# A change to a kernel

A Trainium2 kernel in raw Bass. Each change is traced through the code before it is run; then its result is given, and at the end why.

## The inputs

From the reference program:

~~~python
kernel_name = 'mk_seq_preln_d2_jaxref_r8_4d438c'
~~~

The reference program's inputs, by name, type and shape:

~~~text
L0_attn_query: float32 [8, 256, 256]
L0_attn_key: float32 [2, 256, 256]
L0_attn_value: float32 [2, 256, 256]
L0_attn_Wqkv: float32 [768, 256]
L0_attn_Wproj: float32 [256, 256]
L0_attn_bproj: float32 [256]
L0_ffn_select_weight: float32 [8, 256, 8]
L0_ffn_select_mean_diff: float32 [8, 256]
L0_ffn_imp_center: float32 [8]
L0_ffn_imp_slope: float32 [8]
L0_ffn_lora_update: float32 [8, 256, 8]
L0_ffn_lora_degen: float32 [8, 256, 8]
L0_ffn_bias_w: float32 [8, 256]
L0_ffn_debias_w: float32 [8, 256]
L1_attn_Wq: float32 [16, 256, 16]
L1_attn_bq: float32 [16, 16]
L1_attn_Wk: float32 [4, 256, 16]
L1_attn_bk: float32 [4, 16]
L1_attn_Wv: float32 [4, 256, 16]
L1_attn_bv: float32 [4, 16]
L1_ffn_router_w: float32 [32, 256]
L1_ffn_expert_bias: float32 [32]
L1_ffn_gate_w: float32 [32, 128, 256]
L1_ffn_up_w: float32 [32, 128, 256]
L1_ffn_down_w: float32 [32, 256, 128]
L1_ffn_shared_gate_w: float32 [128, 256]
L1_ffn_shared_up_w: float32 [128, 256]
L1_ffn_shared_down_w: float32 [256, 128]
~~~

## The kernel

This version passes the check below. Parts that the changes do not touch are left out, as marked.

~~~python
from contextlib import ExitStack
import numpy as np
import concourse.bass as bass
from concourse import mybir
ALU = mybir.AluOpType
ACT = mybir.ActivationFunctionType
AX = mybir.AxisListType
F32 = mybir.dt.float32
BF16 = mybir.dt.bfloat16
I32 = mybir.dt.int32
U32 = mybir.dt.uint32
P = 128
SEQS, SEQ, D = 8, 256, 256
TOKENS = SEQS * SEQ
TILES = TOKENS // P
KD = D // P
HEADS, HD = 16, 16
GROUPS = 4
CHUNK = 512
CHUNKS = TOKENS // CHUNK
CT = CHUNK // P
# ... lines 22 to 34 left out
EXPERTS, INNER, TOPK = 32, 128, 4
XW = D + TOPK
TAG = 16384.0
MASKED = -1.0e30
BLOCKS = -(-(TOKENS * TOPK + EXPERTS * (P - 1)) // P)
BLOCKS += -BLOCKS % 4
FEWEST = TOKENS * TOPK // P // 4
EW = 2 * KD * INNER + D
# ... lines 43 to 48 stand in the diff
JOB_BANKS = 8
SLOTS, RESTS = 8, 4
def front_jobs():
    jobs = [(0, "T0"), (0, "T1")]
    for c in range(CHUNKS):
# ... lines 54 to 62 left out
def wave(tick, order):
    return [(stage, tick - WAVE.index(stage)) for stage in order if 0 <= tick - WAVE.index(stage) < CHUNKS]
# ... lines 65 to 83 left out
    first = count + LEAD[layer]
# ... lines 85 to 93 left out
def ended(b):
    return [j for j, (first, size) in enumerate(BATCHES) if first + size - 1 == b]
# ... lines 96 to 121 left out
def two_block_kernel(nc, x_in, wqkv0, wproj, bproj, wffn, debias, wdown, center, slope,
                     wqkv1, bq1, bk1, bv1, router, ebias, wexp_in, out):
    ctx = ExitStack()
    with ctx:
        def sb(name, shape, dt=F32):
            return ctx.enter_context(nc.sbuf_tensor(name, shape, dt))
        def sem(name):
            return ctx.enter_context(nc.semaphore(name))
        def cut(whole, start, size, shape=None, **axes):
            part = whole[:, start:start + size]
            return part.rearrange(shape, **axes) if shape else part
        STACK_C = HEADS * CHUNK
        X_AT, ONE_AT, LAND = 0, TILES * D, 3 * STACK_C
        NORMS_AT, SPLITS_AT = LAND, LAND + TILES * D
# ... lines 136 to 138 left out
        END_AT = V_AT + TILES * HEADS * VW
        V1_AT = CTX_AT + TILES * XW
        arena = sb("arena", [P, END_AT])
# ... lines 142 to 178 left out
        ident = sb("ident", [P, P])
# ... lines 180 to 198 left out
        v = [cut(arena, V_AT, TILES * HEADS * VW, "p (t h w) -> p t h w", t=TILES, h=HEADS),
             cut(arena, V1_AT, TILES * GROUPS * VW, "p (t h w) -> p t h w", t=TILES, h=GROUPS)]
        PARTS_AT = NORMS_AT + 8 * CT * D
        parts = part_slots((PARTS_AT, PARTS_AT + HALF_PARTS + RESTS_SIZE))
        rest = cut(arena, PARTS_AT + HALF_PARTS, RESTS_SIZE, "p (s t) -> p s t", s=RESTS)
# ... lines 204 to 206 left out
        xn4 = cut(arena, CTX_AT, TILES * XW, "p (t d) -> p t d", t=TILES)
        exps = cut(arena, RING_AT_F, P_RING * 2 * SEQ)
        P_WIDTH = (2 * SEQ, SEQ + P)
        p_ring = [cut(exps, 0, P_RING * width, "p (r t) -> p r t", r=P_RING) for width in P_WIDTH]
        work = cut(exps, 0, TILES * TOPK * EXPERTS, "p (t k e) -> p t k e", t=TILES, k=TOPK)
        SMALL = ONE_AT + (EXPERTS - 2) * EW
        most = max(size for _, size in BATCHES) * QT * EXPERTS
        lg, soft, ex, ln = (cut(arena, SMALL + i * most, most, tile_expert, t=most // EXPERTS) for i in range(4))
        sbi = cut(arena, SMALL + 2 * most, most, tile_expert, t=most // EXPERTS)
        slots_e = cut(arena, SMALL + 3 * most, most, tile_expert, t=most // EXPERTS)
        grow = cut(arena, SMALL + 4 * most, most, tile_expert, t=most // EXPERTS)
        part = cut(arena, SMALL + 4 * most, most * TOPK, "p (t k e) -> p t k e", t=most // EXPERTS, k=TOPK)
# ... lines 219 to 225 left out
        rowbuf = cut(arena, ROW_AT, QT * D + 2 * GATE)
        pvs = cut(pvs_all, 0, ROUNDS * SEQ, "p (g q) -> p g q", g=ROUNDS)
        att = cut(rowbuf, 0, QT * D, "p (q d) -> p q d", q=QT)
        ctx_rows = cut(arena, CTX_AT, TILES * D, "p (t d) -> p t d", t=TILES)
        ctx0 = cut(arena, CTX_AT, TILES * D, "p (j q h d) -> p j q h d", j=SEQS, q=QT, h=HEADS)
# ... lines 231 to 237 left out
        mhalf = sb("mhalf", [P, CT])
# ... lines 239 to 243 left out
        pick = cut(arena, PICK_F, TILES * TOPK * EXPERTS, "p (t k e) -> p t k e", t=TILES, k=TOPK)
        sco = cut(arena, PICK_F + TOPK * te, te, tile_expert, t=TILES)
        trash = cut(arena, PICK_F + TOPK * te + te, BLOCKS)
        sg, su, se, sh = (cut(attn_w, i * CHUNK, CHUNK) for i in range(4))
        wsh = cut(exps, P_RING * P_WIDTH[1], EW)
        tagb, pad, valid = (cut(exps, 4 * CHUNK + i * BLOCKS, BLOCKS) for i in range(3))
        after = cut(arena, SMALL, EXPERTS * EXPERTS, "p (e f) -> p e f", e=EXPERTS)
        experts = cut(arena, ONE_AT, EXPERTS * EW)
        mT = [cut(pvs_all, i * CHUNK, CHUNK)[0:MW, :] for i in range(2)]
        xb = cut(pvs_all, 0, 4 * XW, "p (b d) -> p b d", b=4)
        wr = sb("wr", [P, KD, EXPERTS])
        ebb = sb("ebb", [P, EXPERTS])
        iota32 = sb("iota32", [P, EXPERTS])
        iota_p = sb("iota_p", [P, 1])
        tok4 = sb("tok4", [P, TILES, TOPK])
        tag4 = sb("tag4", [P, 4, TOPK])
        near = sb("near", [P, 4])
        spare = sb("spare", [P, 1])
        goes = sb("goes", [P, 4], U32)
        vec = sb("vec", [P, 12])
        ZERO = 2 * D
        zero = sb("zero", [P, ZERO])
        before = sb("before", [P, P], BF16)
        onesb = sb("onesb", [P, P], BF16)
        m8 = cut(ffn_w, 0, TILES * 8, "p (t e) -> p t e", t=TILES)
        i8 = cut(ffn_w, TILES * 8, TILES * 8).bitcast(U32).rearrange("p (t e) -> p t e", t=TILES)
        pk = [sb(f"pk{i}", [P, TILES, TOPK]) for i in range(2)]
        pk8 = sb("pk8", [P, most // EXPERTS, 8])
        picked = m8[:, :, 0:TOPK]
        ps = [sb(f"ps{i}", [P, TILES]) for i in range(2)]
        chosen = cut(products, 0, te // 2).bitcast(BF16).rearrange(tile_expert, t=TILES)
        cnt = [cut(wd_all, i * EXPERTS, EXPERTS) for i in range(6)]
        cnti = [cut(bpb, i * EXPERTS, EXPERTS).bitcast(I32) for i in range(2)]
        slot = cut(bpb, 2 * EXPERTS, TILES * TOPK).bitcast(U32).rearrange("p (t k) -> p t k", t=TILES)
        eb_i = sb("eb_i", [1, BLOCKS], I32)
# ... lines 279 to 284 stand in the diff
        pair_bank = [cut(banks, 1024 * i, 1024) for i in range(2)]
        st_bank, pv_bank = bank[4:7], bank[7]
        scratch = [nc.dram_tensor(f"parts_dram{n}", [CHUNKS, PARTS, c, CHUNK], BF16, kind="Internal").ap()
                   for n, c in ((0, 2 * D), (1, D + GROUPS * HD))]
        xs = nc.dram_tensor("rows_by_expert", [EXPERTS * TOKENS, XW], F32, kind="Internal").ap()
        ys = nc.dram_tensor("results_by_rank", [TOKENS * TOPK + BLOCKS * P, D], F32, kind="Internal").ap()
# ... lines 291 to 351 left out
        slots_read = sem("slots_read")
        tables_made = sem("tables_made")
        counts_ready = sem("counts_ready")
        values_made = sem("values_made")
        spread_ready = sem("spread_ready")
        dest_read = sem("dest_read")
        dest_near = sem("dest_near")
        dest_ready = sem("dest_ready")
        block_passed = sem("block_passed")
        logits_ready = sem("logits_ready")
        chosen_ready = sem("chosen_ready")
        ranks_ready = sem("ranks_ready")
        slots_ready = sem("slots_ready")
        blocks_ready = sem("blocks_ready")
        scattered = sem("scattered")
        moe_step = sem("moe_step")
        sgu_ready = sem("sgu_ready")
# ... lines 369 to 377 left out
        gu_clipped = sem("gu_clipped")
# ... lines 379 to 381 left out
        hidT_copied = sem("hidT_copied")
        hid_ready = sem("hid_ready")
        y_ready = sem("y_ready")
        yb_copied = sem("yb_copied")
        y_stored = [sem(f"y_stored{i}") for i in range(4)]
# ... lines 387 to 392 stand in the diff
        def xs_rows(first):
            return xs[bass.ds(first, P), :]
        def block_trips(eng):
            eng.wait_ge(blocks_ready, 1)
            return eng.value_load(trips_i[0:1, 1:2], min_val=0, max_val=BLOCKS // 4 - FEWEST) + FEWEST
        def wide(row, n):
            return row.broadcast_to([P, n])
# ... lines 400 to 435 left out
        def mid_bank(job):
            return bank[(job - len(JOBS1)) % JOB_BANKS]
        def load_results(eng, k, first, size, landed):
            rows = ys[k * TOKENS:(k + 1) * TOKENS, :].rearrange("(p t) d -> p t d", t=TILES)
            eng.dma_start(yg[:, k, first:first + size, :], rows[:, first:first + size, :]).then_inc(landed, 16)
        def wait_gathered(eng, k, t):
            if k:
                eng.wait_ge(rank_gathered[k - 1], 32)
# ... lines 444 to 450 stand in the diff
            at = slice(first * QT, first * QT + n)
            s0, y, t = soft[:, 0:n, :], ex[:, 0:n, :], grow[:, 0:n, :]
            step(eng.tensor_scalar(y.bitcast(I32), s0.bitcast(I32), -0.5, float(0x5F3759DF), ALU.mult, ALU.add))
            for twice, once in ((-10 / 3, 5.0), (-640 / 27, 20480 / 81)):
                step(eng.tensor_tensor(t, s0, y, ALU.mult))
                step(eng.tensor_tensor(t, t, y, ALU.mult))
                step(eng.scalar_tensor_tensor(out=t, in0=t, scalar=twice, in1=t, op0=ALU.add, op1=ALU.mult))
                step(eng.scalar_tensor_tensor(out=y, in0=t, scalar=once, in1=y, op0=ALU.add, op1=ALU.mult))
# ... lines 459 to 462 left out
        def _(sp):
            xr = x_in.rearrange("(t p) d -> p t d", p=P)
            for c in range(CHUNKS):
                at = slice(c * CT, (c + 1) * CT)
                sp.dma_start(x_first[:, at, :], xr[:, at, :]).then_inc(chunk_loaded[c], 16)
                if c == 0:
                    sp.dma_start(w0[:, :, :], halves(wqkv0)).then_inc(qkv_loaded, 16)
            for dst, src in WEIGHTS:
                sp.dma_start(dst, src).then_inc(weights_loaded, 16)
            def place_ones(c):
                rows = cut(arena, c * STACK_C + STACK_C // 2, STACK_C // 2)
                sp.dma_start(rows.bitcast(BF16)[STACK:ROWS, :].rearrange("p (a b) -> p a b", b=P),
                             onesb[0:2, :].unsqueeze(1).broadcast_to([2, STACK_C // P, P])).then_inc(ones_placed if c + 1 < CHUNKS else last_ones, 16)
            sp.wait_ge(constants_made, CONSTANTS)
            for c in range(CHUNKS - 1):
                place_ones(c)
            def save_front(c):
                for j in range(4 * c, 4 * c + 4):
                    sp.wait_ge(low_ready[0], j + 1)
                    sp.dma_start(scratch[0][c, :, j % 4 * P:(j % 4 + 1) * P, :].rearrange("a r t -> r a t"),
                                 parts0[j % SLOTS]).then_inc(saved[0][j % SLOTS], 16)
            def stack_front(c):
                wait_saved(sp, 0, range(4 * c, 4 * c + 4))
                stack_chunk(sp, 0, c)
# ... lines 487 to 495 left out
            sp.wait_ge(st_ready[0], CS * HEADS)
            sp.dma_start(x[:, :, :], xr).then_inc(x_loaded, 16)
            sp.dma_start(xs.rearrange("(e r) c -> r e c", e=EXPERTS)[0:P, :, :],
                         zero[:, 0:XW].unsqueeze(1).broadcast_to([P, EXPERTS, XW])).then_inc(xs_cleared, 16)
            def save_middle(c):
                for j in range(3 * c, 3 * c + 3):
                    kind = SPLIT1[j][1]
                    row = (0, P, D)[("Q0", "Q1", "K0").index(kind)]
                    rows = GROUPS * HD if kind == "K0" else P
                    sp.wait_ge(low_ready[1], j + 1)
                    sp.dma_start(scratch[1][c, :, row:row + rows, :].rearrange("a r t -> r a t"),
                                 parts[j % SLOTS][0:rows]).then_inc(saved[1][j % SLOTS], 16)
            def stack_middle(c):
                wait_saved(sp, 1, range(3 * c, 3 * c + 3))
                stack_chunk(sp, 1, c)
# ... lines 511 to 516 left out
            wait_maxima(sp, 1, 0)
            stack_middle(2)
            stack_middle(3)
            sp.dma_start(wsh, wexp_in[:, EXPERTS, :]).then_inc(shared_loaded, 16)
            def stack_maxima(b):
                sp.wait_ge(negT_copied[1], b + 1)
                for half in range(2):
                    rows = slice(STACK + half, STACK + half + 1)
                    dst = qs[1][b // CS][rows, :, b % CS * SEQ:(b % CS + 1) * SEQ]
                    sp.dma_start(dst, negT[half * HEADS:(half + 1) * HEADS, :]).then_inc(neg_by_sp, 16)
            def load_experts(first, last):
                sp.dma_start(experts[:, first * EW:last * EW].rearrange("p (e w) -> p e w", w=EW),
                             wexp_in[:, first:last, :]).then_inc(experts_loaded, 16)
            load_experts(27, 30)
            for b in range(SEQS):
                if b >= POOL_NEGS:
                    stack_maxima(b)
                if b in (2, 4, 6):
                    sp.wait_ge(st_ready[1], b * HEADS)
                    wait_maxima(sp, 1, b)
# ... lines 537 to 544 left out
            sp.wait_ge(divided[1], SEQS * QT)
            load_experts(16, 22)
            load_experts(25, 27)
            sp.wait_ge(values_made, 1)
            load_experts(30, EXPERTS)
            trips = block_trips(sp)
            sp.wait_ge(scattered, TILES * TOPK * 16)
            def starts_of(first, size):
                return nc.values_load_multi_w_load_instructions(
                    start_i[0:1, first:first + size] if isinstance(first, int) else start_i[0:1, bass.ds(first, size)],
                    engines=[mybir.EngineType.SP], min_val=0, max_val=EXPERTS * TOKENS - P,
                    skip_runtime_bounds_check_because="a block's first row lies in its expert's rows")[1]
            def load_block(start, b, q, again):
                if again:
                    sp.wait_ge(dest_read, b - 3)
                sp.dma_start(xb[:, q, :], xs_rows(start)).then_inc(xb_loaded[q], 16)
            starts = starts_of(0, 8)
            for b in range(8):
                load_block(starts[b], b, b % 4, b >= 4)
            with sp.Fori(2, trips) as i:
                starts = starts_of(4 * i, 4)
                for j in range(4):
                    load_block(starts[j], 4 * i + j, j, True)
            sp.wait_ge(blocks_ready, 2)
            for n, k in enumerate(range(TOPK - 1, 0, -1)):
                at = TOPK - 1 + n
                stored = sp.value_load(passes_i[0:1, at:at + 1], min_val=(n + 1) * TOKENS // P * 4, max_val=BLOCKS * 4)
                for q in range(4):
                    sp.wait_ge(y_stored[q], stored)
                for first in range(0, TILES, TILES // 2):
# ... lines 575 to 581 stand in the diff
                sp.wait_ge(y_added, added(0, t + 1))
                sp.dma_start(outr[:, t:t + 2, :], x[:, t:t + 2, :]).then_inc(out_done, 16)
            sp.wait_ge(out_done, TILES // 2 * 16)
        @block.gpsimd
        def _(pool):
            pool.memset(ident[:, :], 0.0).then_inc(pool_step, 1)
# ... lines 588 to 591 left out
            pool.memset(mhalf[:, :], -0.5).then_inc(constants_made, 1)
            pool.memset(zero[:, :], 0.0).then_inc(constants_made, 1)
            pool.memset(pk8[:, :, :], -1.0).then_inc(constants_made, 1)
            pool.iota(iota32[:, :], [[1, EXPERTS]], base=0, channel_multiplier=0,
# ... lines 596 to 601 left out
            pool.affine_select(out=ident[:, :], in_=ident[:, :], compare_op=ALU.not_equal, fill=1.0, base=0,
# ... lines 603 to 610 left out
            pool.tensor_copy(identb[:, :], ident[:, :]).then_inc(constants_made, 1)
            for j in range(len(SPLIT0)):
                i = j % SLOTS
                pool.wait_ge(mid_ready[0], j + 1)
                pool.tensor_tensor(parts0[i][:, 2, :], rest0[:, j % RESTS, :], parts0[i][:, 1, :], ALU.subtract
# ... lines 616 to 626 left out
            pool.tensor_tensor(x[:, :, :], x[:, :, :], bpb[:, :].unsqueeze(1).broadcast_to([P, TILES, D]), ALU.add
# ... lines 628 to 630 left out
            def scale(stage, c):
                i = NORM_STAGES.index((stage, c))
                at = slice(c * CT, (c + 1) * CT)
                pool.wait_ge(var_ready[1], i + 1)
                pool.tensor_tensor(rstd[:, at], var[:, at], mhalf[:, :], ALU.pow).then_inc(pool_norm, 1)
                pool.wait_ge(pool_norm, i + 1)
                pool.tensor_tensor(shift[:, at], nmean[:, at], rstd[:, at], ALU.mult).then_inc(norm_ready, 1)
            def low(c):
                for kind in ("Q0", "Q1", "K0"):
# ... lines 640 to 645 left out
                    pool.tensor_tensor(parts[i][0:rows, 2, :], rest[0:rows, j % RESTS, :], parts[i][0:rows, 1, :],
                                       ALU.subtract).then_inc(low_ready[1], 1)
                pool.wait_ge(low_ready[1], j + 1)
            for tick in range(TICKS):
                for stage, c in wave(tick, "FBH"):
                    if stage == "H":
                        low(c)
                    else:
                        scale(stage, c)
# ... lines 655 to 657 left out
            pool.iota(tok4[:, :, :].rearrange("p t k -> p (t k)"), [[1, TILES], [TOKENS, TOPK]], base=0,
                      channel_multiplier=TILES, allow_small_or_imprecise_dtypes=True).then_inc(tables_made, 1)
            pool.iota(trash, [[P, BLOCKS]], base=TOKENS * TOPK, channel_multiplier=1,
                      allow_small_or_imprecise_dtypes=True).then_inc(tables_made, 1)
            def scale_rows(b):
                at = slice(b * QT, (b + 1) * QT)
                pool.wait_ge(rows_var, b + 1)
                pool.tensor_tensor(rstd[:, at], var[:, at], mhalf[:, 0:QT], ALU.pow).then_inc(rows_root, 1)
                pool.wait_ge(rows_root, b + 1)
                pool.tensor_tensor(shift[:, at], nmean[:, at], rstd[:, at], ALU.mult).then_inc(rows_scaled, 1)
            def scatter(j, start, end):
                pool.wait_ge(slots_ready, j + 1)
                for n in range(start, end):
                    t, k = divmod(BATCHES[j][0] * QT * TOPK + n, TOPK)
# ... lines 672 to 692 left out
            scatter(1, 5, 13)
            scale_rows(6)
            scatter(1, 13, 16)
            scatter(2, 0, 5)
            scale_rows(7)
            scatter(2, 5, 16)
            scatter(3, 0, 8)
            scatter(4, 0, 8)
            pool.tensor_tensor(spare[:, :], mhalf[:, 0:1], mhalf[:, 0:1], ALU.mult).then_inc(block_passed, 1)
            with pool.Fori(0, block_trips(pool)) as i:
                for j in range(4):
                    pool.wait_ge(dest_ready, 4 * i + j + 1)
                    pool.wait_ge(yb_copied, 4 * i + j + 1)
                    pool.wait_ge(block_passed, 4 * i + j + 1)
                    pool.tensor_tensor(spare[:, :], mhalf[:, 0:1], mhalf[:, 0:1], ALU.mult).then_inc(block_passed, 1)
                    pool.indirect_dma_start(ys, bass.IndirectOffsetOnAxis(ap=goes[:, j:j + 1], axis=0),
                                            yb[j], None).then_inc(y_stored[j], 16)
        @block.scalar
        def _(act):
            def front():
                def middle(j):
                    i = j % SLOTS
                    job = JOBS0.index(SPLIT0[j])
                    act.wait_ge(front_done, before_job(job + 1, "QKV"))
                    act.activation(parts0[i][:, 1, :], rest0[:, j % RESTS, :], ACT.Copy).then_inc(mid_ready[0], 1)
# ... lines 718 to 723 left out
                for job, (c, kind) in enumerate(JOBS0):
                    src = bank[job % JOB_BANKS]
                    if kind == "V1" and c + 2 < CHUNKS:
                        deviation(c + 2)
                    if kind[0] == "T":
                        act.wait_ge(job_ready[0], job + 1)
                        act.activation(xnT0[:, c % 2, int(kind[1]), :], src, ACT.Copy).then_inc(front_turned, 1)
                    elif kind[0] in "QK":
                        j = SPLIT0.index((c, kind))
# ... lines 733 to 736 left out
                        act.activation(parts0[i][:, 0, :], src, ACT.Copy).then_inc(hi_ready[0], 1)
# ... lines 738 to 741 left out
            def turn_copy(c, kind, dst):
                job = JOBS1.index((c, kind))
                act.wait_ge(job_ready[1], job + 1)
                act.activation(dst, mid_bank(job)[0:dst.shape[0], :], ACT.Copy).then_inc(mid_turned, 1)
            def normalize(stage, c, dst, ready):
                act.wait_ge(norm_ready, NORM_STAGES.index((stage, c)) + 1)
# ... lines 748 to 751 left out
                for t in range(CT):
                    n = c * CT + t
                    act.activation(dst[:, t, :], x[:, n, :], ACT.Identity, bias=shift[:, n:n + 1],
                                   scale=rstd[:, n:n + 1]).then_inc(ready, 1)
# ... lines 756 to 762 left out
            def gate_exp(c):
                act.wait_ge(logit_ready, c + 1)
                act.activation(sc[c % 2][1][:, :, :], sc[c % 2][0][:, :, :], ACT.Exp, scale=-1.0
# ... lines 766 to 782 left out
            def middle(c):
                for kind in ("Q0", "Q1", "K0"):
                    j = SPLIT1.index((c, kind))
                    rows = GROUPS * HD if kind == "K0" else P
                    act.wait_ge(mid_done, done_upto(JOBS1.index((c, kind))))
                    act.activation(parts[j % SLOTS][0:rows, 1, :], rest[0:rows, j % RESTS, :],
                                   ACT.Copy).then_inc(mid_ready[1], 1)
            def copy_maxima(n, b):
# ... lines 791 to 793 left out
                act.activation(negT[:, :], st_bank[RING_AT[n]["m", b, 0] % 3][0:2 * HEADS, 0:SEQ // 2].bitcast(BF16),
                               ACT.Copy).then_inc(negT_copied[n], 1)
# ... lines 796 to 802 left out
            def normalize_row(b, q):
                t = b * QT + q
                act.wait_ge(rows_scaled, b + 1)
                act.activation(xn4[:, t, 0:D], x[:, t, :], ACT.Identity, bias=shift[:, t:t + 1],
                               scale=rstd[:, t:t + 1]).then_inc(rows_ready, 1)
# ... lines 808 to 812 left out
            def shared_tanh(c):
                act.wait_ge(sgu_clipped, c + 1)
                act.activation(se, sg, ACT.Tanh, scale=0.5).then_inc(stanh_ready, 1)
# ... lines 816 to 821 left out
            def attention(n):
                copy_maxima(n, 0)
                for b in range(SEQS):
                    for s in range(HEADS):
# ... lines 826 to 829 left out
                        act.activation(p_ring[n][:, i % P_RING, :], st_bank[RING_AT[n]["s", b, s] % 3][:, 0:P_WIDTH[n]], ACT.Exp,
                                       scale=HD ** -0.5).then_inc(exp_ready[n], 1)
# ... lines 832 to 878 left out
            def copy_xbT(b, p):
                act.wait_ge(xb_turned, b + 1)
                act.activation(xbT[:, p, :, :].rearrange("p k t -> p (k t)"), bank[p][:, 0:D], ACT.Copy
                               ).then_inc(xbT_copied, 1)
            def gate_tanh(b, p):
                act.wait_ge(gu_clipped, b + 1)
                act.activation(ge[:, p, :], gu[:, p, 0, :], ACT.Tanh, scale=0.5).then_inc(ge_ready, 1)
            def store_y(b, p, q, stored):
                act.wait_ge(y_ready, b + 1)
                if stored is not None:
                    act.wait_ge(y_stored[q], stored)
                act.activation(yb[q], bank[6 + p][:, 0:D], ACT.Copy).then_inc(yb_copied, 1)
            def copy_hidT(b, p, again):
# ... lines 892 to 894 left out
                act.activation(hidT[:, p, :], bank[4 + p][:, 0:P], ACT.Copy).then_inc(hidT_copied, 1)
            def act_step(s, p, q, first=8, stored=None):
# ... lines 897 to 899 left out
                if first >= 4:
                    store_y(s - 4, p, q, stored)
# ... lines 902 to 905 left out
            trips = block_trips(act)
            with act.Fori(2, trips) as i:
                for j in range(4):
                    act_step(4 * i + j, j % 2, j, stored=(i - 1) * 16)
            end = trips * 4
            copy_hidT(end - 3, 1, True)
            store_y(end - 4, 0, 0, (trips - 1) * 16)
            gate_tanh(end - 1, 1)
            copy_hidT(end - 2, 0, True)
            store_y(end - 3, 1, 1, (trips - 1) * 16)
# ... lines 916 to 925 stand in the diff
            pe.wait_ge(qkv_loaded, 16)
            def front():
                for job, (c, kind) in enumerate(JOBS0):
                    b = bank[job % JOB_BANKS]
                    old = job - JOB_BANKS
# ... lines 931 to 936 left out
                    if kind[0] == "T":
                        pe.wait_ge(xn_ready, (c + 1) * CT)
                        for t in range(CT):
                            ins = pe.transpose(b[:, t * P:(t + 1) * P], xn0[:, t, m * P:(m + 1) * P], ident[:, :])
# ... lines 941 to 954 left out
            def middle_bank(c, kind):
                job = JOBS1.index((c, kind))
# ... lines 957 to 963 left out
            def turn(c, kind, rows, size=P):
                dst = middle_bank(c, kind)
                at = int(kind[2]) * P
                for t in range(CT):
                    ins = pe.transpose(dst[0:size, t * P:(t + 1) * P], rows[:, t, at:at + size], ident[:, :])
                ins.then_inc(job_ready[1], 1)
            def wait_turned(c, kind):
                pe.wait_ge(mid_turned, turned_upto(JOBS1.index((c, kind))))
# ... lines 972 to 1265 left out
            pe.wait_ge(sdown_added, TOKENS // CHUNK * 2)
            def turn_block(i, q):
                p = q % 2
                pe.wait_ge(xb_loaded[q], (i + 1) * 16)
                for k in range(KD):
                    ins = pe.transpose(bank[p][:, k * P:(k + 1) * P], xb[:, q, k * P:(k + 1) * P], ident[:, :])
                ins.then_inc(xb_turned, 1)
            def experts_of(first):
                return nc.values_load_multi_w_load_instructions(
                    eb_i[0:1, bass.ds(first, 8)], engines=[mybir.EngineType.PE], min_val=0, max_val=EXPERTS - 1,
                    skip_runtime_bounds_check_because="the vector engine clamps every entry to the last expert")[1]
            def gate_up(b, e, p):
                pe.wait_ge(xbT_copied, b + 1)
                for k in range(KD):
                    ins = pe.matmul(bank[2 + p][:, 0:2 * INNER], xbT[:, p, k, :],
# ... lines 1281 to 1283 left out
            def turn_hidden(b, p):
                pe.wait_ge(hid_ready, b + 1)
                pe.transpose(bank[4 + p][:, 0:P], hid[:, p, :], ident[:, :]).then_inc(hid_turned, 1)
            def down(b, e, p):
                pe.wait_ge(hidT_copied, b + 1)
                pe.matmul(bank[6 + p][:, 0:D], hidT[:, p, :], experts[:, bass.ds(e * EW + 2 * KD * INNER, D)],
# ... lines 1290 to 1312 left out
            trips = block_trips(pe)
            with pe.Fori(2, trips - 1) as i:
                four_blocks(i, True)
            four_blocks(trips - 1, False)
            end = trips * 4
            e = experts_of(end - 8)
            gate_up(end - 1, e[7], 1)
            finish_step(end, e, 8, 0)
# ... lines 1321 to 1326 stand in the diff
            steps = [0, 0]
            def step(n, ins):
                steps[n] += 1
                ins.then_inc(dve_step[n], 1)
                dve.wait_ge(dve_step[n], steps[n])
            def front_norm(c):
# ... lines 1333 to 1341 left out
                dve.tensor_scalar(var[:, at], mv[:, at, 1], EPS, None, ALU.add).then_inc(var_ready[0], 1)
                dve.wait_ge(sd_ready, c + 1)
                step(0, dve.reciprocal(rstd[:, at], sd[:, at]))
                if c:
                    dve.wait_ge(job_ready[0], JOBS0.index((c - 1, "T1")) + 1)
                for t in tiles:
                    dve.tensor_scalar(xn0[:, t - c * CT, :], x_first[:, t, :], mv[:, t, 0:1], rstd[:, t:t + 1],
                                      ALU.subtract, ALU.mult).then_inc(xn_ready, 1)
            def front():
                front_norm(0)
                front_norm(1)
                for job, (c, kind) in enumerate(JOBS0):
                    b = bank[job % JOB_BANKS]
                    if kind[0] in "QK":
                        j = SPLIT0.index((c, kind))
# ... lines 1357 to 1359 left out
                        dve.tensor_tensor(rest0[:, j % RESTS, :], b, parts0[j % SLOTS][:, 0, :], ALU.subtract
# ... lines 1361 to 1368 left out
            def add_pairs(c, kinds):
                for i, kind in enumerate(kinds):
                    job = JOBS1.index((c, kind))
                    rows = x[:, c * CT + 2 * i:c * CT + 2 * i + 2, :]
                    dve.wait_ge(job_ready[1], job + 1)
                    dve.tensor_tensor(rows, rows, mid_bank(job).rearrange("p (t d) -> p t d", t=2), ALU.add
                                      ).then_inc(mid_done, 1)
            def statistics(c, last):
                at = slice(c * CT, (c + 1) * CT)
                dve.wait_ge(mid_done, done_upto(JOBS1.index((c, last))))
# ... lines 1379 to 1394 left out
            def gate(c):
# ... lines 1396 to 1403 left out
                dve.wait_ge(mid_done, done_upto(JOBS1.index((c, "SL1"))))
# ... lines 1405 to 1457 left out
            def then(ins):
                moe_steps[0] += 1
                ins.then_inc(moe_step, 1)
                dve.wait_ge(moe_step, moe_steps[0])
            def shared_clip(c):
# ... lines 1463 to 1467 left out
                dve.tensor_scalar(sg, bank[up][:, :], CLAMP, -CLAMP, ALU.min, ALU.max)
                dve.tensor_scalar(su, bank[up + 1][:, :], CLAMP, -CLAMP, ALU.min, ALU.max).then_inc(sgu_clipped, 1)
            def shared_hidden(c):
                dve.wait_ge(sgu_clipped, c + 1)
                then(dve.scalar_tensor_tensor(out=su, in0=sg, scalar=0.5, in1=su, op0=ALU.mult, op1=ALU.mult))
# ... lines 1473 to 1475 left out
                dve.scalar_tensor_tensor(out=sh, in0=se, scalar=1.0, in1=su, op0=ALU.add, op1=ALU.mult
                                         ).then_inc(shid_ready, 1)
            def shared_add(c):
                for j in range(2):
                    dve.wait_ge(sdown_ready, 2 * c + j + 1)
                    xt = x[:, c * CT + 2 * j:c * CT + 2 * j + 2, :]
                    dve.tensor_tensor(xt, xt, bank[2 * (c % 2) + j][:, :].rearrange("p (t d) -> p t d", t=2), ALU.add
                                      ).then_inc(sdown_added, 1)
            rows, blocks, upto, over, these = (cnt[i] for i in range(5))
            def count_blocks():
                ee = [P, EXPERTS, EXPERTS]
                dve.wait_ge(counts_ready, 1)
                then(dve.tensor_copy(rows[:, :], bank[7][:, 0:EXPERTS]))
                then(dve.tensor_scalar(cnti[0][:, :], rows[:, :], float(P - 1), None, ALU.add))
                then(dve.tensor_scalar(cnti[1][:, :], cnti[0][:, :], P.bit_length() - 1, None, ALU.logical_shift_right))
                then(dve.tensor_copy(blocks[:, :], cnti[1][:, :]))
                then(dve.tensor_tensor(after, iota32[:, :].unsqueeze(2).broadcast_to(ee),
                                       iota32[:, :].unsqueeze(1).broadcast_to(ee), ALU.is_ge))
                then(dve.tensor_tensor(after, after, blocks[:, :].unsqueeze(1).broadcast_to(ee), ALU.mult))
                then(dve.tensor_reduce(upto[:, :], after, AX.X, ALU.add))
                start, expert, fresh, end_row, nth, lead, total, raw, live = (vec[:, i:i + 1] for i in range(9))
                then(dve.tensor_scalar(over[:, :], upto[:, :], iota_p[:, 0:1], None, ALU.is_le))
                dve.tensor_reduce(raw, over[:, :], AX.X, ALU.add)
                then(dve.tensor_tensor(these[:, :], over[:, :], blocks[:, :], ALU.mult))
                then(dve.tensor_reduce(nth, these[:, :], AX.X, ALU.add))
                then(dve.tensor_scalar(expert, raw, float(EXPERTS - 1), None, ALU.min))
                then(dve.tensor_scalar(over[:, :], iota32[:, :], expert, None, ALU.is_equal))
                then(dve.tensor_tensor(these[:, :], over[:, :], rows[:, :], ALU.mult))
                then(dve.tensor_reduce(total, these[:, :], AX.X, ALU.add))
                then(dve.tensor_tensor(nth, iota_p[:, 0:1], nth, ALU.subtract))
                then(dve.tensor_scalar(nth, nth, float(P), None, ALU.mult))
                then(dve.tensor_scalar(lead, total, float(-P), 0.0, ALU.add, ALU.max))
                then(dve.tensor_tensor(lead, lead, nth, ALU.min))
                then(dve.tensor_tensor(live, upto[:, EXPERTS - 1:EXPERTS], iota_p[:, 0:1], ALU.is_gt))
                dve.tensor_tensor(fresh, nth, lead, ALU.subtract)
                then(dve.tensor_tensor(end_row, total, lead, ALU.subtract))
                then(dve.tensor_tensor(end_row, end_row, live, ALU.mult))
                dve.scalar_tensor_tensor(out=start, in0=expert, scalar=float(TOKENS), in1=lead, op0=ALU.mult, op1=ALU.add
                                         ).then_inc(values_made, 1)
            def place_blocks():
                dve.wait_ge(spread_ready, 1)
                starts, owners, froms, ends = (bank[6][:, i * P:i * P + BLOCKS] for i in range(4))
# ... lines 1518 to 1520 left out
                then(dve.tensor_scalar(valid, froms, iota_p[:, 0:1], None, ALU.is_le))
                then(dve.scalar_tensor_tensor(out=valid, in0=ends, scalar=iota_p[:, 0:1], in1=valid,
                                              op0=ALU.is_gt, op1=ALU.mult))
                then(dve.scalar_tensor_tensor(out=pad, in0=valid, scalar=0.0, in1=trash, op0=ALU.is_equal, op1=ALU.mult))
                then(dve.tensor_scalar(trips_i[:, 0:1], upto[0:1, EXPERTS - 1:EXPERTS], float(3 - 4 * FEWEST), None, ALU.add))
                dve.tensor_scalar(trips_i[:, 1:2], trips_i[:, 0:1], 2, None, ALU.logical_shift_right).then_inc(blocks_ready, 1)
                lowest = EXPERTS - TOPK
                then(dve.tensor_scalar(passes_i[:, 0:TOPK - 1], upto[0:1, lowest:EXPERTS - 1], 3.0, None, ALU.add))
                dve.tensor_scalar(passes_i[:, TOPK - 1:], passes_i[:, 0:TOPK - 1], 2, 4, ALU.logical_shift_right,
                                  ALU.logical_shift_left).then_inc(blocks_ready, 1)
            def pair(n, b, k):
                count = b * len(PAIRS[n]) + k
                src = pair_bank[count % 2]
                dve.wait_ge(unit_ready[n], count + 1)
                (qt, h0, nh, nk), (_, h1, _, _) = PAIRS[n][k]
                if n == 0:
                    out = mx[b % 2][:, :, h0:h0 + nh]
# ... lines 1538 to 1542 left out
                if k == len(PAIRS[n]) - 1:
# ... lines 1544 to 1547 left out
                    dve.scalar_tensor_tensor(out=neg[:, :, 1, :], in0=mx[b % 2][:, :, :], scalar=-1.0, in1=neg[:, :, 0, :],
                                             op0=ALU.mult, op1=ALU.subtract).then_inc(neg_ready[n], 1)
            def row_statistics(b):
# ... lines 1551 to 1557 left out
                dve.tensor_scalar(var[:, at], mv[:, at, 1], EPS, None, ALU.add)
# ... lines 1559 to 1566 left out
            def add_soft(j):
                n = BATCHES[j][1] * QT
                dve.wait_ge(soft_ready, j + 1)
                step(1, dve.scalar_tensor_tensor(out=soft[:, 0:n, :], in0=lg[:, 0:n, :], scalar=0.0, in1=ln[:, 0:n, :],
                                                 op0=ALU.max, op1=ALU.add))
                root_of(dve, lambda ins: step(1, ins), j)
            def top_four(j):
# ... lines 1574 to 1576 left out
                step(1, dve.tensor_tensor(sbi[:, 0:n, :], sco[:, t0:t0 + n, :],
                                          ebb[:, :].unsqueeze(1).broadcast_to([P, n, EXPERTS]), ALU.add))
# ... lines 1579 to 1584 left out
                step(1, dve.tensor_copy(pk8[:, 0:n, 0:TOPK], i8[:, t0:t0 + n, 0:TOPK]))
# ... lines 1586 to 1588 left out
            def pick_four(j):
# ... lines 1590 to 1595 left out
                with nc.allow_low_precision("sums of four zeros and ones"):
                    dve.tensor_reduce(chosen[:, at, :], pick[:, at, :, :].rearrange("p t k e -> p t e k"),
                                      AX.X, ALU.add).then_inc(chosen_ready, 1)
# ... lines 1599 to 1602 left out
            def find_slots(j):
# ... lines 1604 to 1617 left out
                dve.tensor_copy(slot[:, at, :], pk[1][:, at, :]).then_inc(slots_ready, 1)
# ... lines 1619 to 1692 left out
            for k in range(KD):
# ... lines 1694 to 1697 left out
                ins = dve.tensor_tensor(prod[:, k, NSEL * SELW + NSEL:FW].rearrange("p (n s) -> p n s", s=LORA),
                                        upd_w[:, k], wdb[:, k].unsqueeze(2).broadcast_to([P, NSEL, LORA]), ALU.mult)
            ins.then_inc(products_made, 1)
            dve.wait_ge(job_ready[1], JOBS1.index((0, "CN0")) + 1)
            dve.tensor_copy(constb[:, :], mid_bank(JOBS1.index((0, "CN0")))[:, 0:FW]).then_inc(mid_done, 1)
# ... lines 1703 to 1724 left out
            def clip(b, p):
                dve.wait_ge(gu_ready, b + 1)
                dve.tensor_scalar(gu[:, p, :, :].rearrange("p g i -> p (g i)"), bank[2 + p][:, 0:2 * INNER],
                                  CLAMP, -CLAMP, ALU.min, ALU.max).then_inc(gu_clipped, 1)
            def product(b, p):
                dve.wait_ge(gu_clipped, b + 1)
                dve.scalar_tensor_tensor(out=gu[:, p, 1, :], in0=gu[:, p, 0, :], scalar=0.5, in1=gu[:, p, 1, :],
                                         op0=ALU.mult, op1=ALU.mult).then_inc(hid_step, 1)
            def hidden(b, p, again):
# ... lines 1734 to 1737 left out
                dve.scalar_tensor_tensor(out=hid[:, p, :], in0=ge[:, p, :], scalar=1.0, in1=gu[:, p, 1, :],
                                         op0=ALU.add, op1=ALU.mult).then_inc(hid_ready, 1)
            def read_tags(b, q):
                dve.wait_ge(xb_turned, b + 1)
                dve.tensor_tensor(tag4[:, q, :], xb[:, q, D:XW], tagb[:, bass.ds(b, 1)].broadcast_to([P, TOPK]),
                                  ALU.subtract).then_inc(dest_read, 1)
            def find_nearest(b, q):
                dve.wait_ge(dest_read, b + 1)
                dve.tensor_reduce(near[:, q:q + 1], tag4[:, q, :], AX.X, ALU.min, apply_absolute_value=True
                                  ).then_inc(dest_near, 1)
            def find_rows(b, q, stored):
                dve.wait_ge(dest_near, b + 1)
                if stored is not None:
                    dve.wait_ge(y_stored[q], stored)
                dve.scalar_tensor_tensor(out=goes[:, q:q + 1], in0=near[:, q:q + 1], scalar=float(TOKENS * TOPK - 1),
                                         in1=pad[:, bass.ds(b, 1)], op0=ALU.min, op1=ALU.max).then_inc(dest_ready, 1)
            def dve_step_moe(s, p, q, first=8, stored=None):
                clip(s - 1, 1 - p)
                product(s - 1, 1 - p)
                read_tags(s - 1, (q - 1) % 4)
                if first >= 4:
                    find_nearest(s - 4, q)
                hidden(s - 1, 1 - p, first >= 3)
                if first >= 4:
                    find_rows(s - 4, q, stored)
            def score_product(first, last):
                at = slice(first, last)
                then(dve.tensor_tensor(work[:, at, :, :], pick[:, at, :, :],
                                       sco[:, at, :].unsqueeze(2).broadcast_to([P, last - first, TOPK, EXPERTS]), ALU.mult))
                then(dve.tensor_reduce(pk[0][:, at, :], work[:, at, :, :], AX.X, ALU.add))
            dve.wait_ge(experts_loaded, 16 * 9)
            for b in range(1, 8):
                dve_step_moe(b, b % 2, b % 4, b)
                if 3 * (b - 1) < TILES:
                    score_product(3 * (b - 1), min(3 * b, TILES))
            then(dve.tensor_reduce(ps[0][:, :], pk[0][:, :, :], AX.X, ALU.add))
            then(dve.tensor_scalar(ps[1][:, :], ps[0][:, :], 1e-20, None, ALU.add))
            then(dve.reciprocal(ps[0][:, :], ps[1][:, :]))
            dve.tensor_tensor(pk[1][:, :, :], pk[0][:, :, :],
                              ps[0][:, :].unsqueeze(2).broadcast_to([P, TILES, TOPK]), ALU.mult).then_inc(weights_made, 1)
            trips = block_trips(dve)
            with dve.Fori(2, trips) as i:
                for j in range(4):
                    dve_step_moe(4 * i + j, j % 2, j, stored=(i - 1) * 16)
            end = trips * 4
            dve_step_moe(end, 0, 0, stored=(trips - 1) * 16)
            for j in range(1, 4):
                find_nearest(end - 4 + j, j)
                find_rows(end - 4 + j, j, (trips - 1) * 16)
# ... lines 1787 to 1798 stand in the diff
    qkv = a["L0_attn_Wqkv"].reshape(HEADS, 3, HD, D)
    qkv = np.concatenate([qkv[:, 0].transpose(2, 1, 0).reshape(D, D), qkv[:, 1].transpose(2, 1, 0).reshape(D, D),
                          qkv[:, 2].transpose(2, 0, 1).reshape(D, D)], axis=1)
    def by_dim(w):
        return w.transpose(1, 2, 0).reshape(w.shape[1], -1)
# ... lines 1804 to 1816 left out
    return [a["L0_attn_query"].reshape(TOKENS, D), qkv, a["L0_attn_Wproj"].T, a["L0_attn_bproj"].reshape(1, D),
# ... lines 1818 to 1821 left out
def kernel(**inputs):
# ... lines 1823 to 1826 left out
    for n, a in enumerate(_layout(inputs)):
# ... lines 1828 to 1830 left out
    args.append(nc.dram_tensor("out", (TOKENS, D), F32, kind="ExternalOutput").ap())
# ... lines 1832 to 1835 left out
~~~

## The check

Each version is built for the chip and then run in the instruction-level simulator with its race detector on. The run must end, and the outputs must be finite and agree with the reference within bounds. A version can fail by a data race, a semaphore race, a deadlock, NaN or inf, wrong values, a read of memory that it has not written, or a refusal by the build. The simulator fills memory that was never written with NaN and refuses most reads of bytes that still belong to an earlier tile.

## Change 1, to the kernel above

~~~diff
--- before.py
+++ after.py
@@ -43,6 +43,8 @@
 CLAMP = 7.0
 LAST_PARTS = 4
 PART = TILES // LAST_PARTS
+PE_TILES = tuple(range(1, TILES, 2))
+DVE_TILES = tuple(range(0, TILES, 2))
 P_RING = 8
 ROUND = 4
 ROUNDS = HEADS // ROUND
@@ -279,6 +281,7 @@
         start_i = sb("start_i", [1, BLOCKS], I32)
         trips_i = sb("trips_i", [1, 2], I32)
         passes_i = sb("passes_i", [1, 2 * (TOPK - 1)], I32)
+        spread_w = cut(arena, SPLITS_AT, TOPK * len(PE_TILES) * P, "p (k i q) -> p k i q", k=TOPK, i=len(PE_TILES))
         yg = cut(arena, ONE_AT, TOPK * TILES * D, "p (k t d) -> p k t d", k=TOPK, t=TILES)
         banks = ctx.enter_context(nc.psum_tensor("banks", [P, 8 * 512], F32))
         bank = [cut(banks, 512 * i, 512) for i in range(8)]
@@ -387,6 +390,8 @@
         rank_gathered = [sem(f"rank{k}_gathered") for k in range(1, TOPK)]
         last_gathered = [sem(f"last_gathered{i}") for i in range(LAST_PARTS)]
         weights_made = sem("weights_made")
+        weight_spread = sem("weight_spread")
+        y_multiplied = sem("y_multiplied")
         y_added = sem("y_added")
         SPLITS = (SPLIT0, SPLIT1)
         QK_ROWS = D + GROUPS * HD
@@ -444,7 +449,11 @@
             else:
                 eng.wait_ge(last_gathered[t // PART], 16)
         def added(k, t):
-            return (TOPK - 1 - k) * TILES + t + 1
+            if k:
+                return (TOPK - 1 - k) * len(DVE_TILES) + DVE_TILES.index(t) + 1
+            return (TOPK - 1) * len(DVE_TILES) + t + 1
+        def multiplied(k, t):
+            return (TOPK - 1 - k) * len(PE_TILES) + PE_TILES.index(t) + 1
         def root_of(eng, step, j):
             first, size = BATCHES[j]
             n = size * QT
@@ -575,7 +584,7 @@
                     load_results(sp, k, first, TILES // 2, rank_gathered[k - 1])
             for q in range(4):
                 sp.wait_ge(y_stored[q], trips * 16)
-            for i in range(0, LAST_PARTS, 2):
+            for i in range(LAST_PARTS):
                 load_results(sp, 0, i * PART, PART, last_gathered[i])
             outr = out.rearrange("(t p) d -> p t d", p=P)
             for t in range(0, TILES, 2):
@@ -916,10 +925,11 @@
             copy_hidT(end - 1, 1, True)
             store_y(end - 2, 0, 2, (trips - 1) * 16)
             store_y(end - 1, 1, 3, (trips - 1) * 16)
-            for q in range(4):
-                act.wait_ge(y_stored[q], trips * 16)
-            for i in range(1, LAST_PARTS, 2):
-                load_results(act, 0, i * PART, PART, last_gathered[i])
+            act.wait_ge(weights_made, 1)
+            for k in range(TOPK - 1, -1, -1):
+                for i, t in enumerate(PE_TILES):
+                    act.activation(spread_w[:, k, i, :], ident[:, :], ACT.Copy, scale=pk[1][:, t, k:k + 1]
+                                   ).then_inc(weight_spread, 1)
         @block.tensor
         def _(pe):
             pe.wait_ge(constants_made, CONSTANTS)
@@ -1321,6 +1331,13 @@
             turn_hidden(end - 1, 1)
             down(end - 2, e[6], 0)
             down(end - 1, e[7], 1)
+            pe.wait_ge(gu_clipped, end)
+            for k in range(TOPK - 1, -1, -1):
+                for i, t in enumerate(PE_TILES):
+                    pe.wait_ge(weight_spread, multiplied(k, t))
+                    wait_gathered(pe, k, t)
+                    pe.matmul(bank[i // 2][:, i % 2 * D:(i % 2 + 1) * D], spread_w[:, k, i, :], yg[:, k, t, :],
+                              start=(k == TOPK - 1), stop=(k == 0), skip_group_check=True).then_inc(y_multiplied, 1)
         @block.vector
         def _(dve):
             dve.wait_ge(constants_made, CONSTANTS)
@@ -1787,12 +1804,17 @@
             dve.wait_ge(weights_made, 1)
             dve.wait_ge(sdown_added, TOKENS // CHUNK * 2)
             for k in range(TOPK - 1, -1, -1):
-                for t in range(TILES):
+                for t in DVE_TILES:
                     wait_gathered(dve, k, t)
                     if k < TOPK - 1:
                         dve.wait_ge(y_added, added(k + 1, t))
                     dve.scalar_tensor_tensor(out=x[:, t, :], in0=yg[:, k, t, :], scalar=pk[1][:, t, k:k + 1],
                                              in1=x[:, t, :], op0=ALU.mult, op1=ALU.add).then_inc(y_added, 1)
+                    if k == 0:
+                        i = PE_TILES.index(t + 1)
+                        dve.wait_ge(y_multiplied, multiplied(0, t + 1))
+                        dve.tensor_tensor(x[:, t + 1, :], x[:, t + 1, :], bank[i // 2][:, i % 2 * D:(i % 2 + 1) * D],
+                                          ALU.add).then_inc(y_added, 1)
 _SHAPES = "inputs as laid out below"
 def _layout(i):
     a = {n: np.asarray(v) for n, v in i.items()}
~~~

### Trace

1. The hunks in order.
 - `PE_TILES` = 1,3,…,15 and `DVE_TILES` = 0,2,…,14, eight each (TILES = 2048/128 = 16).
 - `spread_w`: an arena view at `SPLITS_AT`, 4·8·128 = 4096 words.
 - Semaphores `weight_spread` and `y_multiplied`.
 - `added` renumbered; `multiplied` new.
 - SP loads all four parts of rank 0.
 - ACT loses its `y_stored` waits and two loads, and gains 32 scaled copies of `ident` into `spread_w`.
 - PE gains a `gu_clipped` wait and 32 matmuls into banks 0–3.
 - DVE keeps the even tiles and adds PSUM halves to the odd tiles at k = 0.

2. Does `spread_w` lie on live bytes? STACK_C = 16·512 = 8192, so LAND = 24576 and `SPLITS_AT` = 28672; the view ends at 32768. `experts` starts at ONE_AT = 4096 and takes 32·768 = 24576 words, ending at exactly 28672. `yg` takes 16384 words from 4096 and ends at 20480. `PARTS_AT` is 24576 + 8·4·256 = 32768, where the view ends. The printed neighbours touch it without overlap. Positions such as CTX_AT, RING_AT_F and PICK_F are in left-out lines, so full disjointness cannot be shown; nothing printed contradicts it.

3. Are the sources of `spread_w` written first? ACT has `act.wait_ge(weights_made, 1)`, raised by the DVE product that writes `pk[1]`. `ident` is a constant from the start. The copy has a [P,1] pointer scale, which an ACTIVATE accepts. PE waits `multiplied(k, t)` on `weight_spread`: 1 for (3,1), 8 for (3,15), 9 for (2,1), 32 for (0,15). ACT issues in the same k, i order, one increment each. Closed.

4. Do the moved loads lose an order? SP has `sp.wait_ge(y_stored[q], trips * 16)` for all q before the loop that now runs i = 0..3. Each part puts 16 on its own `last_gathered[i]`, and `wait_gathered` asks for 16. ACT no longer touches `yg`, so its removed waits guarded nothing else that is printed. Closed.

5. Do the `y_added` numbers match? For k = 3, 2, 1 DVE makes eight increments each, 24 in all. `added(2,0)` = 8+1 = 9, the ninth. At k = 0, t = 0 gives 25 and tile 1 gives 26; t = 14 and 15 give 39 and 40. `added(0,t)` = 24+t+1 yields 25, 26, 39, 40. SP waits `added(0, t+1)` before storing pair t, t+1. Odd tiles have no earlier rank update in x, and their shared-expert write is covered by `sdown_added`. Closed, with no cyclic wait: ACT, PE, DVE and SP progress in the same rank order.

6. Are banks 0–3 free when PE starts? Banks 0 and 1 held the turned blocks; `gate_up` waits `xbT_copied` up to b + 1, and the last call is for `end - 1`. Banks 2 and 3 were read by `clip`; `pe.wait_ge(gu_clipped, end)` covers block end − 1. Closed.

7. Operand check: stationary is a 128×128 fp32 diagonal, moving is [128, 256], and the output is 256 fp32, half a bank. The DVE add has one PSUM input. All legal.

8. Do the accumulation flags fit two tiles per bank? The line is `bank[i // 2][:, i % 2 * D:(i % 2 + 1) * D]` with `start=(k == TOPK - 1)`. The Trainium skill's PSUM page states that a first matmul clears the written-bits over the whole 2 KiB bank for the quadrants it writes, leaving data, and that a later matmul without that flag overwrites where the bit is clear. With k outer and i inner, bank 0 goes:
 - k = 3, i = 0, start: all bits cleared, columns 0–255 hold w3·y3 of tile 1, their bits set.
 - k = 3, i = 1, start: all bits of bank 0 cleared again, columns 256–511 written and set. Columns 0–255 keep data but have clear bits.
 - k = 2, i = 0, no start: bits clear, so w2·y2 overwrites w3·y3 of tile 1.
 - k = 2, i = 1: bits set, so it adds.
 - k = 1 and k = 0: both halves add.
 Tile 1 ends with ranks 2, 1, 0 only; tile 3 ends with all four.

9. Does anything rescue the lost term? The same happens for i = 2, 4, 6 in banks 1–3, so tiles 1, 5, 9 and 13 lose rank 3. `skip_group_check=True` asks for the group check to be left out and does not alter the bits. DVE adds nothing else to those tiles: `for t in DVE_TILES` covers only even ones. A quarter of the tokens miss one of four normalized expert contributions, finite and wrong, on every schedule.

10. Does DVE read a bank PE is still writing? At k = 0 matmul i = 0 raises `y_multiplied` to 25, DVE waits 25 and reads columns 0–255 of bank 0, while matmul i = 1 writes columns 256–511 of bank 0. Tile 3 is in the same loaded part, and no wait holds that matmul for the DVE read. The bytes are disjoint, so this is no byte race, but the PSUM page says such a pair on one bank and quadrant can collide even at disjoint columns. Whether the two overlap depends on timing. This is a second, possible fault.

11. Weighing: the bit clearing in step 8 is certain on any schedule; the collision in step 10 depends on overlap and on bank-level detection. Aliasing in left-out lines is not shown. The forecast is a run that ends with finite outputs, wrong in tiles 1, 5, 9 and 13, with a bank conflict as the alternative.

Verdict before the run: it gives wrong values (chance of passing: 4 in 100).

### Result

The version failed with a data race.

~~~text
PsumBankConflict: PSUM bank conflict (core 0): DVE READ(banks) and the earlier PE WRITE(banks) both use PSUM bank 0, partitions 0-31, and nothing orders them: the earlier instruction is PE instruction #3102 and engine DVE is only synchronized with PE instructions through #3101.
Prior Instruction I-7139 :  PE Matmult wait:S[last_gathered0]>=16 out=[dt.float32@banks_set+256:[[4096, 128], [1, 256]]] in=[dt.float32@arena_set+4864:[[45312, 128], [1, 256]], dt.float32@arena_set+28800:[[45312, 128], [1, 128]]] start_tensor_calc=False stop_tensor_calc=True tile_size=(128, 128) tile_position=(0, 0)  update:S[y_multiplied]++1
Current Instruction I-9225 : DVE TensorTensor wait:S[y_multiplied]>=25 out=[dt.float32@arena_set+256:[[45312, 128], [1, 256]]] in=[dt.float32@arena_set+256:[[45312, 128], [1, 256]], dt.float32@banks_set:[[4096, 128], [1, 256]]] op=AluOpType.add  update:S[y_added]++1
~~~

## Trying a fix

Step 10 found this: DVE's I-9225, behind y_multiplied>=25, reads bank 0 from column 0 while I-7139, PE #3102, writes it at +256; DVE is synchronized through #3101. Step 8's clearing comes from the same sharing. One bank per odd tile cures both; a longer wait cures only the conflict.

~~~diff
--- before.py
+++ after.py
@@ -1333,9 +1333,10 @@
             down(end - 1, e[7], 1)
             pe.wait_ge(gu_clipped, end)
+            pe.wait_ge(yb_copied, end)
             for k in range(TOPK - 1, -1, -1):
                 for i, t in enumerate(PE_TILES):
                     pe.wait_ge(weight_spread, multiplied(k, t))
                     wait_gathered(pe, k, t)
-                    pe.matmul(bank[i // 2][:, i % 2 * D:(i % 2 + 1) * D], spread_w[:, k, i, :], yg[:, k, t, :],
+                    pe.matmul(bank[i][:, 0:D], spread_w[:, k, i, :], yg[:, k, t, :],
                               start=(k == TOPK - 1), stop=(k == 0), skip_group_check=True).then_inc(y_multiplied, 1)
         @block.vector
@@ -1814,5 +1815,5 @@
                         i = PE_TILES.index(t + 1)
                         dve.wait_ge(y_multiplied, multiplied(0, t + 1))
-                        dve.tensor_tensor(x[:, t + 1, :], x[:, t + 1, :], bank[i // 2][:, i % 2 * D:(i % 2 + 1) * D],
+                        dve.tensor_tensor(x[:, t + 1, :], x[:, t + 1, :], bank[i][:, 0:D],
                                           ALU.add).then_inc(y_added, 1)
 _SHAPES = "inputs as laid out below"
~~~

Eight odd tiles take eight banks, so each start clears only its own tile's bits, and DVE reads a bank after its last matmul. The new risk is banks 4 to 7: the last down waits for hidT_copied at end, and yb_copied reaches end, one per block, covering ACT's reads of banks 6 and 7. Counts of y_multiplied and y_added stay the same. Aliasing of spread_w with left-out views remains the main doubt. Chance of passing: 88 in 100.

The patched version passed the check.

The run confirms that the patched version orders its bank accesses and gives values within bounds; it was not run on a chip. The patch cures both faults and gives up no part of the change, at the price of taking banks 4 to 7 too. `pe.wait_ge(yb_copied, end)` was not tested alone and looks redundant: ACT issues its `weight_spread` copies after every `store_y`. The forecast's doubt about `spread_w` rested on left-out lines.

## Why change 1 failed

The deciding rule is in the Trainium skill's PSUM page: two engines may not use one bank × quadrant together, even at disjoint columns. Before the change the final loop worked on `yg`, `pk[1]` and `x` alone, all in SBUF, so no PE write could meet a DVE read there.

The second fault's rule is that `start` clears the written-bits of the whole bank in the quadrants written, so two sums open at once in one bank × quadrant cannot both set it.

On a chip the accesses can overlap: the page reports a collision error and wrong read data. Whether they would overlap here was not run.

The trace in hindsight. Step 10 found the exact pair and the right value, 25, but step 11 put it second: "the collision in step 10 depends on overlap and on bank-level detection". It was assumed, unchecked, that detection needs overlap in time. The check has a race detector, and step 10 had already shown that no wait separates the pair. Bank 0 is met at the first k = 0 add, before the outputs could be compared, so the bank conflict came first.

Steps 8 and 9 stand by the PSUM page, but the lost rank 3 was never seen in a run, since the bank conflict ended the failing one.

To carry over. When another engine accesses a PSUM bank × quadrant that PE also writes, check that every matmul into it, at whatever columns, is ordered before that access or after it, and rank an unordered pair ahead of wrong values. When two sums on disjoint columns are open there at once, also check that only the first matmul issued there sets the start flag, or give each result its own bank.
